# A change to a kernel

A Trainium2 kernel in raw Bass. Each change is traced through the code before it is run; then its result is given, and at the end why.

## The inputs

The reference program's inputs, by name, type and shape:

~~~text
x: float32 [1250, 512]
src: int32 [20000]
dst: int32 [20000]
L0_gnn_W1: float32 [512, 1024]
L0_gnn_b1: float32 [1024]
L0_gnn_W2: float32 [1024, 512]
L0_gnn_b2: float32 [512]
L0_mix_w_qkv: float32 [1536, 512]
L0_mix_w_out: float32 [512, 512]
L0_mix_b_out: float32 [512]
L0_ffn_w_gating: float32 [512, 6]
L0_ffn_gamma: float32 [512]
L0_ffn_w1: float32 [6, 512, 256]
L0_ffn_w2: float32 [6, 256, 512]
~~~

## The kernel

This version passes the check below. Parts that the changes do not touch are left out, as marked.

~~~python
import concourse.bass as bass
from concourse import mybir
from contextlib import ExitStack, contextmanager
class Steps:
    def __init__(self, eng, sem):
        self.eng, self.sem, self.n, self.i, self.per = eng, sem, 0, None, 0
    def mark(self, ins):
        ins.then_inc(self.sem, 1)
        self.n += 1
    def wait(self):
        self.eng.wait_ge(self.sem, self.n if self.i is None else self.i * self.per + self.n)
    def link(self, ins):
        self.mark(ins)
        self.wait()
    @contextmanager
    def loop(self, count, per):
        base = self.n
# ... lines 18 to 23 left out
def gps_layer_kernel(nc, x_d, src_d, dst_d, dstt_d, W1_d, b1_d, W2_d, b2_d, wqkv_d, wout_d, bout_d, wg_d, gamma_d,
                     w1_d, w2_d, out_d, slots_d, yslots_d):
    fp32, fp16, i32, i16 = mybir.dt.float32, mybir.dt.float16, mybir.dt.int32, mybir.dt.int16
    ALU, ACT, AX = mybir.AluOpType, mybir.ActivationFunctionType, mybir.AxisListType
    ds = bass.ds
    N, D = x_d.shape
    H = W1_d.shape[1]
    EX, HE = w1_d.shape[0], w1_d.shape[2]
    B = 125
# ... lines 33 to 43 stand in the diff
    UN = 1.0 / (S6 * S6)
    EPS = 1e-5
    DH = 64
    QS = DH ** -0.5
    TS = 128
    NT = 16
    BIG = 12582912.0
    EXACT = 2048.0
    KTILE = S6 * N
    BDS = 1.0 / (KTILE * 1024.0)
    CXS = 1.0 / (16.0 * N)
    base = 16512
    PP = base
    Q = PP + 50048
    RR = Q + 57344
    S = RR + 20480
    T = S + 20480
    WO = T + 20480
    X = WO + 8192
    MI = X + 20480
    at = [MI]
    def sb(name, shape, dt, off):
        return nc.alloc_sbuf_tensor_at(name, shape, dt, offset=off)
    def misc(name, shape, dt):
        n = mybir.dt.size(dt) if hasattr(mybir.dt, "size") else {fp32: 4, i32: 4, fp16: 2, i16: 2}[dt]
        for s in shape[1:]:
            n *= s
        off = at[0]
        at[0] += (n + 31) // 32 * 32
        assert at[0] <= 229368, name
        return sb(name, shape, dt, off)
    xnT = sb("xnT", [128, KC, 2, N], fp16, PP)
    wqkv = sb("wqkv", [128, KC, 2, 3 * D], fp16, PP + 20032)
# ... lines 77 to 83 stand in the diff
    hTlo = sb("hTlo", [128, HC, N], fp16, Q + 32768)
    ftmp = sb("ftmp", [128, 2, 512], fp32, Q + 52800)
    w1s = sb("w1s", [128, EX * KC * 2 * HE], fp16, Q)
    w2s = sb("w2s", [128, EX * EC * 2 * D], fp16, Q + 24576)
    qf = sb("qf", [128, KC, N], fp32, RR)
    hThi = sb("hThi", [128, HC, N], fp16, RR)
# ... lines 90 to 97 left out
    qq = sb("qq", [128, KC, 2, N], fp16, S)
# ... lines 99 to 103 left out
    acc = sb("acc", [B, NB, D], fp32, T)
    ex = sb("ex", [128, 2, 512], fp32, WO)
    kf = sb("kf", [B, 2, D], fp32, WO + 4096)
    wom = sb("wom", [128, KC, 2, D], fp16, WO)
    xm = sb("xm", [B, 2, D], fp32, WO)
    xet = sb("xet", [B, 2, D], fp32, WO + 4096)
    xv = sb("xv", [B, NB, D], fp32, X)
    xg = sb("xg", [B, NB, 2, D], fp16, X)
    h2 = sb("h2", [B, NB, 2, D], fp16, X)
    xmT = sb("xmT", [128, 2, 512], fp32, Q + 49152)
    xs = sb("xs", [TS, 2, 2, D], fp16, PP)
    xsT = sb("xsT", [128, 2, 2 * KC, TS], fp16, PP + 4096)
    hid = sb("hid", [128, 2, EC * TS], fp32, PP + 8192)
# ... lines 117 to 123 stand in the diff
    onf = misc("onf", [B, 128], fp32)
    onh = misc("onh", [B, 128], fp16)
    zeh = misc("zeh", [B, 128], fp16)
    tri = misc("tri", [B, B], fp16)
    mbd = misc("mbd", [128, 128], fp32)
    key = misc("key", [B, ET], fp32)
# ... lines 130 to 136 left out
    oh16 = misc("oh16", [B, NB * EX], fp16)
    bia = misc("bia", [B, D], fp32)
    wgs = misc("wgs", [128, KC, EX], fp32)
# ... lines 140 to 148 stand in the diff
    mv = misc("mv", [B, NB, 2], fp32)
    rs = misc("rs", [B, NB], fp32)
    rs64 = misc("rs64", [B, NB], fp32)
# ... lines 152 to 158 left out
    eid = misc("eid", [1, 16], i32)
    zrow = sb("zrow", [128, 2 * D], fp16, PP + 44640)
    i_dt = sb("i_dt", [80, 2, B], i32, PP + 46720)
# ... lines 162 to 175 stand in the diff
    hbank = [bank[b][:, :].bitcast(fp16) for b in range(8)]
    uses = [1] * 8
    signals = [1] * 8
    first, told = {}, {}
    def claim(stage, counts, signalled=True):
        for b, n in counts.items():
# ... lines 182 to 198 stand in the diff
    claim("w1", {b: 4 for s in SETS for b in s})
    claim("w2", {4: P2, 5: P2})
    claim("l2", {0: P2, 1: P2})
    claim("xmT", {2: P2, 3: P2})
    claim("gate", {6: P2, 7: P2})
    claim("route", {4: 1, 5: 1})
# ... lines 205 to 207 left out
    ctx = ExitStack()
    with ctx:
        def sem(name):
            return ctx.enter_context(nc.semaphore(name))
        full = [sem(f"bank{b}_written") for b in range(8)]
        free = [sem(f"bank{b}_read") for b in range(8)]
        def can_write(pe, stage, b, k=0):
            pe.wait_ge(free[b], first[stage, b] + k)
        def is_full(eng, stage, b, k=0):
            eng.wait_ge(full[b], k + (told[stage, b] + 1))
        def was_read(eng, stage, b, k=0):
            eng.wait_ge(free[b], k + (first[stage, b] + 1))
        x_in = [sem("x_in0"), sem("x_in1")]
        dt_in, de_in, se_in = sem("dst_tiles_in"), sem("dst_in"), sem("src_in")
        wq_in = [sem(f"wqkv_in{c}") for c in range(KC)]
        small_in, wo_in, bia_in = sem("small_in"), sem("wout_in"), sem("bias_in")
# ... lines 224 to 230 stand in the diff
        wqhi, wqlo = sem("wqkv_hi"), sem("wqkv_lo")
        dsteps, asteps, psteps = sem("vector_step"), sem("scalar_step"), sem("gpsimd_step")
        ranges, counts = sem("tile_ranges"), sem("window_counts")
# ... lines 234 to 236 left out
        eq_free = [sem("exp_q_used0"), sem("exp_q_used1")]
        wohi, wolo = sem("wout_hi"), sem("wout_lo")
        cxhi, cxlo = sem("context_hi"), sem("context_lo")
        mhi, qn_ready, qhi = sem("M_hi"), sem("q_scaled"), sem("q_hi")
        keyed, slots_free, chi = sem("tile_keyed"), sem("ring_slots"), sem("counts_hi")
# ... lines 242 to 265 left out
        def _(sp):
            xh = x_d.rearrange("(t p) f -> p t f", p=B)
            for h in range(2):
                for a, b in HALVES:
                    sp.dma_start(xv[a:b, 5 * h:5 * h + 5, :], xh[a:b, 5 * h:5 * h + 5, :]).then_inc(x_in[h], 16)
            sp.dma_start(i_dt[:, :, :], dstt_d.rearrange("(r p) e -> p r e", p=80)).then_inc(dt_in, 16)
            sp.dma_start(i_de[:, :], dst_d).then_inc(de_in, 16)
            sp.dma_start(i_se[:, :], src_d).then_inc(se_in, 16)
            wq = wqkv_d.rearrange("(c p) n -> p c n", p=128)
            for c in range(KC):
                sp.dma_start(wqst[:, c, :], wq[:, c, :]).then_inc(wq_in[c], 16)
            sp.dma_start(wgs[:, :, :], wg_d.rearrange("(c p) e -> p c e", p=128)).then_inc(small_in, 16)
            sp.dma_start(b1s[:, :], b1_d).then_inc(small_in, 16)
            sp.dma_start(gam[:, :], gamma_d).then_inc(small_in, 16)
            sp.wait_ge(zrow_r, 1)
            sp.dma_start(slots_d.rearrange("(k p) d -> p k d", p=TS),
                         zrow[:, :].rearrange("p (a d) -> p a d", a=1).to_broadcast([TS, NT, 2 * D]))\
                .then_inc(cleared, 16)
# ... lines 284 to 291 stand in the diff
                if n >= 3:
                    sp.wait_ge(glo, n - 2)
                    sp.wait_ge(ghi, n - 2)
                dst = gstage[:, n % 3, :] if n < KC else gstage[:, n % 3, :].rearrange("p (c n) -> p c n", c=2)
                sp.dma_start(dst, w).then_inc(g_in[n % 3], 16)
            for s in SETS:
# ... lines 298 to 301 left out
            for n in range(2 * EX):
                if n >= 5:
                    sp.wait_ge(elo, n - 4)
                    sp.wait_ge(ehi, n - 4)
# ... lines 306 to 308 left out
            sp.wait_ge(scattered, 16 * NB)
            with sp.Fori(0, NT // 2) as k:
                for u in range(2):
                    sp.wait_ge(full[u], k + told["xs", u])
# ... lines 313 to 315 left out
            for h in range(2):
                sp.wait_ge(fin, 5 * h + 5)
                for a, b in HALVES:
                    sp.dma_start(oh[a:b, 5 * h:5 * h + 5, :], acc[a:b, 5 * h:5 * h + 5, :]).then_inc(stored, 16)
            sp.wait_ge(stored, 64)
        @block.gpsimd
# ... lines 322 to 356 stand in the diff
            pool.dma_start(bst[:, :], borow).then_inc(bia_in, 16)
            pool.iota(code[:, :, :], [[0, NB], [-1, EX]], base=EX, channel_multiplier=0,
                      allow_small_or_imprecise_dtypes=True)
            pool.iota(tnum[:, :, :], [[0, EX], [1, NB]], base=0, channel_multiplier=0,
# ... lines 361 to 371 stand in the diff
                    o = n * KC * 2 * HE
                    w = w1s[:, o:o + KC * 2 * HE].rearrange("p (c h n) -> p c h n", c=KC, h=2)
                    f = est[:, n % 5, :].rearrange("p (c n) -> p c n", c=KC)
# ... lines 375 to 378 left out
                pool.tensor_tensor(out=w[:, :, 1, :], in0=f, in1=w[:, :, 0, :], op=ALU.subtract).then_inc(elo, 1)
# ... lines 380 to 382 left out
            for u in range(2):
                pool.wait_ge(xe_h[u], P2)
# ... lines 385 to 388 left out
            for u in range(2):
                pool.wait_ge(y_out[u], 16 * (NT // 2) + 16)
# ... lines 391 to 395 left out
        def _(pe):
            for b in range(8):
                pe.sem_inc(full[b], 1)
                pe.sem_inc(free[b], 1)
            for u in range(2):
                pe.sem_inc(ctx_used[u], 1)
            def split_mm(out, lhs, rhs, start, stop, **kw):
                for n, (a, b) in enumerate(((0, 0), (0, 1), (1, 0))):
                    last = pe.matmul(out, lhs(a), rhs(b), start=start and n == 0, stop=stop and n == 2, **kw)
                return last
            pe.wait_ge(consts, 13)
            with pe.Fori(0, P2) as k:
                for u in range(2):
                    pe.wait_ge(xhi_ready[u], k + 1)
                    pe.wait_ge(xlo_ready[u], k + 2)
                    can_write(pe, "xT", u, k)
                    for c in range(KC):
                        for p in range(2):
                            last = pe.transpose(hbank[u][:, 128 * (2 * c + p):128 * (2 * c + p) + B],
                                                xhl[:, u, p, 128 * c:128 * c + 128], idh[0:B, 0:B])
                    last.then_inc(full[u], 1)
# ... lines 417 to 420 left out
            def kv_block(k, u):
                for z in range(2):
# ... lines 423 to 429 left out
                    last.then_inc(full[b], 1)
            def ctx_block(k, u):
# ... lines 432 to 435 left out
                for p in range(KC):
                    cols = slice(128 * p, 128 * p + 128)
                    split_mm(bank[4][:, cols], lambda h: kv[:, u, 1, h, cols], lambda h: kv[:, u, 0, h, cols],
                             False, False, skip_group_check=True)
                    for h in range(2):
                        last = pe.matmul(bank[5][:, p:p + 1], kv[:, u, 0, h, cols], onh[:, 0:1],
                                         start=False, stop=False, skip_group_check=True)
                last.then_inc(ctx_used[u], 1)
            for b in (4, 5):
                pe.matmul(bank[b][:, 0:1], zeh[:, :], zeh[:, 0:1], start=True, stop=False, skip_group_check=True)
# ... lines 446 to 457 stand in the diff
                ctx_block(k, 0)
                kv_block(k + 1, 0)
                ctx_block(k, 1)
            kv_block(P2 - 1, 1)
            ctx_block(P2 - 1, 0)
            def q_rows(k, u):
                for (a, n), b in zip(CH, SETS[u]):
# ... lines 465 to 468 left out
                    last.then_inc(full[b], 1)
            q_rows(0, 0)
            ctx_block(P2 - 1, 1)
            for b in (4, 5):
                pe.matmul(bank[b][:, 0:1], zeh[:, :], zeh[:, 0:1], start=False, stop=True,
                          skip_group_check=True).then_inc(full[b], 1)
# ... lines 475 to 523 stand in the diff
                    for h, C in enumerate((Chi, Clo)):
                        last = pe.matmul(bank[7][0:B, ds(i, 1)], C[:, a, ds(i * B, B)], onh[:, 0:1],
                                         start=(a == 0 and h == 0), stop=(a == NB - 1 and h == 1))
                return last
            with pe.Fori(0, NB - 1) as i:
                degree(i)
            degree(NB - 1).then_inc(full[7], 1)
            can_write(pe, "deg", 5)
            pe.wait_ge(ind_r, 1)
            pe.matmul(bank[5][0:1, 0:1], large[:, 0:1], onh[:, 0:1], start=True, stop=True).then_inc(full[5], 1)
            pe.wait_ge(diag_r, 1)
            for i in range(NB):
# ... lines 536 to 539 left out
                if i % 4 == 3 or i == NB - 1:
                    last.then_inc(full[b], 1)
            was_read(pe, "deg", 5)
            some_low = pe.value_load(flg[0:1, 0:1], min_val=0, max_val=1)
            for u in range(2):
                pe.wait_ge(xg_h[u], P2)
                pe.wait_ge(xg_l[u], P2 + 1)
            with pe.Fori(0, 2) as k:
                for u in range(2):
                    for (a, n), b in zip(CH, SETS[u]):
                        can_write(pe, "l1", b, k)
                        cols = ds(k * 256 + u * 128, 128)
# ... lines 552 to 563 left out
                        last.then_inc(full[b], 1)
# ... lines 565 to 569 left out
            with pe.Fori(0, HC // 2) as k:
                for u in range(2):
                    for (a, n), b in zip(CH, SETS[u]):
# ... lines 573 to 576 left out
                        last.then_inc(full[b], 1)
# ... lines 578 to 659 left out
            def expert_out(k, u, e):
# ... lines 661 to 667 left out
                last.then_inc(full[6 + u], 1)
# ... lines 669 to 682 left out
        def _(act):
# ... lines 684 to 688 left out
            with act.Fori(0, P2) as k:
                for u in range(2):
                    act.wait_ge(xn_ready[u], k + 1)
                    act.activation(xhl[:, u, 0, :], xnt[:, u, :], ACT.Copy).then_inc(xhi_ready[u], 1)
                for u in range(2):
                    is_full(act, "xT", u, k)
                    act.activation(xnT[:, :, :, ds(k * (2 * B) + u * B, B)].rearrange("p c h n -> p (c h) n"),
                                   hbank[u][:, :].rearrange("p (c n) -> p c n", n=128)[:, :, 0:B], ACT.Copy)\
                        .then_inc(free[u], 1)
            for c in range(KC):
                act.wait_ge(wq_in[c], 16)
                act.activation(wqkv[:, c, 0, :], wqst[:, c, :], ACT.Copy, scale=S6).then_inc(wqhi, 1)
            def k_block(k, u):
# ... lines 702 to 704 left out
                act.activation(kf[:, u, :], bank[2 * u][0:B, :], ACT.Relu, scale=UN).then_inc(free[2 * u], 1)
# ... lines 706 to 710 left out
                act.activation(kv[:, u, 0, 0, :], kf[:, u, :], ACT.Copy, scale=S6).then_inc(khi[u], 1)
# ... lines 712 to 714 left out
            for u in range(2):
                act.wait_ge(klo[u], P2 + 1)
            with act.Fori(0, 2) as k:
                for m in range(6):
                    (a, n), b = CH[m % 3], SETS[m // 3][m % 3]
                    is_full(act, "q", b, k)
                    act.wait_ge(eq_free[m % 2], k * 3 + (m // 2 + 1))
                    act.activation(ex[:, m % 2, 0:n], bank[b][:, 0:n], ACT.Exp, scale=UN * QS)
                    act.activation(qf[:, ds(k * 2 + m // 3, 1), a:a + n],
                                   bank[b][:, 0:n].rearrange("p (a n) -> p a n", a=1), ACT.Relu, scale=UN * QS)\
                        .then_inc(free[b], 1)
            act.wait_ge(wo_in, 16)
            for u in range(2):
                act.wait_ge(eq_free[u], 7)
            act.activation(wom[:, :, 0, :], wost[:, :, :], ACT.Copy, scale=S6).then_inc(wohi, 1)
# ... lines 730 to 749 stand in the diff
                for u in range(2):
                    act.wait_ge(xg_t[u], k + 1)
                    act.activation(xg[:, ds(k * 2 + u, 1), 0, :],
                                   xgt[:, u, :].rearrange("p (a n) -> p a n", a=1), ACT.Copy).then_inc(xg_h[u], 1)
            for b in range(3):
                is_full(act, "dbc", b)
                m = min(4 * B, N - 4 * B * b)
                act.activation(dbc[:, 4 * B * b:4 * B * b + m], bank[b][:, 0:m], ACT.Copy).then_inc(free[b], 1)
            for n in range(KC):
                act.wait_ge(g_in[n % 3], 16 * (n // 3 + 1))
                act.activation(W1s[:, n, 0, :], gstage[:, n % 3, :], ACT.Copy, scale=S6).then_inc(ghi, 1)
# ... lines 761 to 767 left out
            for n in range(KC, KC + HC // 2):
                act.wait_ge(g_in[n % 3], 16 * (n // 3 + 1))
                c = 2 * (n - KC)
                act.activation(W2s[:, c:c + 2, 0, :], gstage[:, n % 3, :].rearrange("p (c n) -> p c n", c=2),
                               ACT.Copy, scale=S6).then_inc(ghi, 1)
# ... lines 773 to 776 left out
            with S_.loop(HC // 2, 2):
                k = S_.i
                for m in range(6):
# ... lines 780 to 784 left out
                    act.activation(ftmp[:, m % 2, 0:n], bank[b][:, 0:n], ACT.Relu, scale=1.0 / S6,
                                   bias=bcur[:, m // 3:m // 3 + 1]).then_inc(free[b], 1)
# ... lines 787 to 790 left out
            with act.Fori(0, P2) as k:
                for u in range(2):
                    i = k * 2 + u
                    is_full(act, "w2", 4 + u, k)
                    act.activation(h2[:, ds(i, 1), 0, :], bank[4 + u][0:B, :].rearrange("p (a n) -> p a n", a=1),
                                   ACT.Copy, scale=dv64[:, ds(i, 1)]).then_inc(h2hi[u], 1)
# ... lines 797 to 843 left out
            def y_tile(k, u):
                is_full(act, "yo", 6 + u, k)
                act.wait_ge(y_out[u], k * 16 + 16)
                act.activation(yv[:, u, :], bank[6 + u][:, :], ACT.Copy, scale=UN).then_inc(free[6 + u], 1)
# ... lines 848 to 864 left out
        def _(dve):
            V = Steps(dve, dsteps)
            dve.sem_inc(slots_free, R)
# ... lines 868 to 879 left out
            dve.reciprocal(rc[:, :], rc[:, :]).then_inc(rc1, 1)
            dve.wait_ge(rs1, 1)
            V.link(dve.tensor_scalar(rs64[:, :], rs[:, :], S6, None, ALU.mult))
            with dve.Fori(0, P2) as k:
                for u in range(2):
                    i = k * 2 + u
                    dve.wait_ge(xlo_ready[u], k + 1)
                    dve.tensor_scalar(xnt[:, u, :], xv[:, ds(i, 1), :].rearrange("p a n -> p (a n)"),
                                      mv[:, ds(i, 1), 0], rs64[:, ds(i, 1)],
                                      ALU.subtract, ALU.mult).then_inc(xn_ready[u], 1)
                for u in range(2):
                    dve.wait_ge(xhi_ready[u], k + 1)
                    dve.wait_ge(full[u], k + told["xT", u])
                    dve.tensor_tensor(xhl[:, u, 1, :], xnt[:, u, :], xhl[:, u, 0, :], ALU.subtract)\
                        .then_inc(xlo_ready[u], 1)
            for c in range(KC):
                dve.wait_ge(wqhi, c + 1)
                dve.scalar_tensor_tensor(wqkv[:, c, 1, :], wqst[:, c, :], S6, wqkv[:, c, 0, :],
                                         ALU.mult, ALU.subtract).then_inc(wqlo, 1)
            dve.wait_ge(consts, 12)
# ... lines 900 to 903 left out
            V.link(dve.tensor_scalar(f_s[:, 1, :], f_s[:, 1, :], BIG, BIG, ALU.add, ALU.subtract))
            V.link(dve.tensor_copy(f_s[:, 2, :], i_de[:, :]))
            V.mark(dve.scalar_tensor_tensor(srb[:, :], f_s[:, 1, :], -float(B), f_s[:, 0, :], ALU.mult, ALU.add))
            V.link(dve.scalar_tensor_tensor(key[:, :], f_s[:, 1, :], float(N), f_s[:, 2, :], ALU.mult, ALU.add))
            dve.wait_ge(dt_in, 16)
# ... lines 909 to 936 stand in the diff
                    .then_inc(kf_ready[u], 1)
                dve.wait_ge(vhi[u], k + 1)
                dve.scalar_tensor_tensor(kv[:, u, 1, 1, :], bank[2 * u + 1][0:B, :], 1.0 / S6, kv[:, u, 1, 0, :],
                                         ALU.mult, ALU.subtract).then_inc(free[2 * u + 1], 1)
                dve.wait_ge(khi[u], k + 1)
                dve.scalar_tensor_tensor(kv[:, u, 0, 1, :], kf[:, u, :], S6, kv[:, u, 0, 0, :],
                                         ALU.mult, ALU.subtract).then_inc(klo[u], 1)
            with dve.Fori(0, P2) as k:
                for u in range(2):
                    k_low(k, u)
                    for s in range(ET // NB):
                        t = k * (2 * ET // NB) + (u * (ET // NB) + s)
                        last = dve.tensor_scalar(oneb[:, ds(t * B, B)], colb[:, :], srb[:, ds(t, 1)], None,
                                                 ALU.is_equal)
                    last.then_inc(onehots, 1)
            is_full(dve, "ctx", 4)
            is_full(dve, "ctx", 5)
            for p in range(KC):
# ... lines 955 to 962 stand in the diff
                    (a, n), b = CH[m % 3], SETS[m // 3][m % 3]
                    was_read(dve, "q", b, k)
                    q = qf[:, ds(k * 2 + m // 3, 1), a:a + n].rearrange("p a n -> p (a n)")
                    dve.scalar_tensor_tensor(q, ex[:, m % 2, 0:n], 1.0, q, ALU.min, ALU.add)\
                        .then_inc(eq_free[m % 2], 1)
            dve.wait_ge(wohi, 1)
            dve.scalar_tensor_tensor(wom[:, :, 1, :], wost[:, :, :], S6, wom[:, :, 0, :], ALU.mult, ALU.subtract)\
# ... lines 970 to 984 stand in the diff
                    dve.tensor_tensor(qq[:, p, 1, a:a + m], qf[:, p, a:a + m], qq[:, p, 0, a:a + m], ALU.subtract)\
# ... lines 986 to 1014 stand in the diff
            was_read(dve, "deg", 7)
            dve.tensor_scalar(large[:, :], dmax[:, :], EXACT, None, ALU.is_gt).then_inc(ind_r, 1)
            dve.wait_ge(dinv_r, 1)
            for i in range(NB):
                last = dve.tensor_scalar(diag[:, i, :], idf[0:B, 0:B], dinv[:, i:i + 1], None, ALU.mult)
# ... lines 1020 to 1023 left out
            dve.tensor_scalar(flg[0:1, 0:1], bank[5][0:1, 0:1], 0.0, None, ALU.is_gt).then_inc(free[5], 1)
            with dve.Fori(0, P2) as k:
                for u in range(2):
                    i = k * 2 + u
                    dve.wait_ge(xg_l[u], k + 1)
                    dve.tensor_scalar(xgt[:, u, :], xv[:, ds(i, 1), :].rearrange("p a n -> p (a n)"),
                                      mv[:, ds(i, 1), 0], rs64[:, ds(i, 1)],
                                      ALU.subtract, ALU.mult).then_inc(xg_t[u], 1)
# ... lines 1032 to 1036 left out
            for n in range(KC):
                dve.wait_ge(ghi, n + 1)
                dve.scalar_tensor_tensor(W1s[:, n, 1, :], gstage[:, n % 3, :], S6, W1s[:, n, 0, :],
                                         ALU.mult, ALU.subtract).then_inc(glo, 1)
            for b in range(3):
                was_read(dve, "dbc", b)
            def y_full(k, m):
# ... lines 1044 to 1046 left out
                dve.tensor_tensor(ftmp[:, m % 2, 0:n], bank[b][:, 0:n], dbc[:, a:a + n], ALU.mult)\
                    .then_inc(free[b], 1)
# ... lines 1049 to 1061 left out
            for n in range(KC, KC + HC // 2):
                dve.wait_ge(ghi, n + 1)
                c = 2 * (n - KC)
                dve.scalar_tensor_tensor(W2s[:, c:c + 2, 1, :], gstage[:, n % 3, :].rearrange("p (c n) -> p c n", c=2),
                                         S6, W2s[:, c:c + 2, 0, :], ALU.mult, ALU.subtract).then_inc(glo, 1)
# ... lines 1067 to 1215 left out
~~~

## The check

Each version is built for the chip and then run in the instruction-level simulator with its race detector on. The run must end, and the outputs must be finite and agree with the reference within bounds. A version can fail by a data race, a semaphore race, a deadlock, NaN or inf, wrong values, a read of memory that it has not written, or a refusal by the build. The simulator fills memory that was never written with NaN and refuses most reads of bytes that still belong to an earlier tile.

## Change 1, to the kernel above

~~~diff
--- before.py
+++ after.py
@@ -33,11 +33,9 @@
     NB = N // B
     KC, HC, EC = D // 128, H // 128, HE // 128
     ET = src_d.shape[1]
-    W = 25
-    JW = B // W
-    NW = N // W
-    WC = NB * W
-    R = 32
+    TT = 2
+    R = 8 // TT
+    WIN = [(0, 4), (4, 4), (8, 2)]
     CH = [(0, 417), (417, 417), (834, 416)]
     P2 = NB // 2
     S6 = 64.0
@@ -77,7 +75,11 @@
     Chi = sb("Chi", [B, NB, N], fp16, PP)
     Clo = sb("Clo", [B, NB, N], fp16, PP + 25024)
     oneb = sb("oneb", [B, ET * B], fp16, Q)
-    ring = sb("ring", [B, R * WC], fp16, Q + 40000)
+    ring = sb("ring", [B, R * TT * N], fp16, RR)
+    colw = sb("colw", [B, NB, B], i16, Q + 44096)
+    strip = sb("strip", [B, 2 * N - B], fp16, Q + 46656)
+    sel = sb("sel", [2 * KC, KC, 128], fp32, Q + 42048)
+    rc8 = sb("rc8", [2 * KC, N], fp32, T + 8192)
     W1s = sb("W1s", [128, KC, 2, H], fp16, Q)
     W2s = sb("W2s", [128, HC, 2, D], fp16, Q + 16384)
     gstage = sb("gstage", [128, 3, 1024], fp32, Q + 32768)
@@ -117,7 +119,6 @@
     hids = sb("hids", [128, 2, 2, EC * TS], fp16, PP + 10240)
     yv = sb("yv", [TS, 2, D], fp32, PP + 12288)
     gat = sb("gat", [B, NB, D], fp32, PP + 16384)
-    colw = misc("colw", [B, NB, W], i16)
     colb = misc("colb", [B, B], i16)
     idh = misc("idh", [128, 128], fp16)
     idf = misc("idf", [128, 128], fp32)
@@ -140,9 +141,9 @@
     b1s = misc("b1s", [128, HC], fp32)
     gam = misc("gam", [128, KC], fp32)
     gm64 = misc("gm64", [128, KC], fp32)
-    negw = misc("negw", [B, NW], fp32)
+    negw = misc("negw", [B, NB], fp32)
     tix = misc("tix", [80, 4], fp32)
-    iow = misc("iow", [80, NW], fp32)
+    iow = misc("iow", [80, NT], fp32)
     tab = misc("tab", [1, 128], i32)
     flg = misc("flg", [1, 4], i32)
     st = misc("st", [B, NB, 6], fp32)
@@ -162,14 +163,14 @@
     i_de = sb("i_de", [B, ET], i32, PP + 46720 + 1024)
     i_se = sb("i_se", [B, ET], i32, PP + 46720 + 1664)
     bst = sb("bst", [B, D], fp32, Q + 40000)
-    mbd_k = sb("mbd_k", [128, KC, 128], fp32, T + 4096)
-    E0 = Q + 40000 + 8192
+    ksum = sb("ksum", [128, KC, 2 * KC], fp32, T + 4096)
+    E0 = Q + 51456
     f_dt = sb("f_dt", [80, 2, B], fp32, E0)
     f_mm = sb("f_mm", [80, 2, 2], fp32, E0 + 1024)
-    f_in = sb("f_in", [80, 3, 2, NW], fp32, E0 + 1088)
-    f_g = sb("f_g", [80, 2, 2, NW], fp32, E0 + 2336)
-    f_e = sb("f_e", [NW, 8], fp32, E0 + 3200)
-    f_tri = sb("f_tri", [NW, NW + 14], fp32, E0 + 3264)
+    f_in = sb("f_in", [80, 3, 2, NB], fp32, E0 + 1088)
+    f_g = sb("f_g", [80, 2, 2, NB], fp32, E0 + 2336)
+    f_e = sb("f_e", [NB, 8], fp32, E0 + 3200)
+    f_tri = sb("f_tri", [NB, NB + 6], fp32, E0 + 3264)
     f_s = sb("f_s", [B, 3, ET], fp32, E0 + 3584)
     rt = sb("rt", [B, 16, NB, EX], fp32, WO)
     bank = [nc.alloc_psum_tensor(f"bank{b}", [128, 512], fp32) for b in range(8)]
@@ -182,17 +183,17 @@
             first[stage, b], told[stage, b] = uses[b], signals[b]
             uses[b] += n
             signals[b] += n * signalled
-    WB = [0, 1, 2, 3, 6]
     SETS = [(0, 1, 2), (3, 6, 7)]
     claim("xT", {0: P2, 1: P2})
     claim("rng", {7: 1, 6: 1})
     claim("kv", {0: P2, 1: P2, 2: P2, 3: P2})
     claim("ctx", {4: 1, 5: 1})
     claim("q", {b: 2 for s in SETS for b in s})
-    claim("M", {0: 2, 1: 2})
+    claim("heads", {0: 1, 1: 1, 2: 1})
+    claim("M", {4: 2, 5: 2})
     claim("den", {b: 2 for s in SETS for b in s})
-    claim("win", {b: NB for b in WB}, signalled=False)
-    claim("mix", {4: NB})
+    claim("win", {b: P2 for s in SETS for b in s})
+    claim("mix", {4: P2, 5: P2})
     claim("deg", {7: 1, 5: 1})
     claim("dbc", {0: 1, 1: 1, 2: 1})
     claim("l1", {b: 2 for s in SETS for b in s})
@@ -224,7 +225,7 @@
         g_in = [sem(f"gcn_weight_in{b}") for b in range(3)]
         e_in = [sem(f"expert_in{b}") for b in range(5)]
         consts = sem("constants")
-        cst0 = sem("constants_cleared")
+        cst0, sel_half = sem("constants_cleared"), sem("heads_one_sided")
         bias_added = sem("bias_added")
         rc1, rs1 = sem("var_reciprocal"), sem("rstd")
         xn_ready, xhi_ready, xlo_ready = ([sem(f"{n}{u}") for u in range(2)] for n in ("xn", "xn_hi", "xn_lo"))
@@ -284,8 +285,9 @@
             sp.wait_ge(wqlo, KC)
             sp.wait_ge(wqhi, KC)
             sp.dma_start(wost[:, :, :], wout_d.rearrange("(c p) n -> p c n", p=128)).then_inc(wo_in, 16)
-            for b in WB:
-                can_write(sp, "win", b, NB)
+            for s in SETS:
+                for b in s:
+                    was_read(sp, "win", b, P2 - 1)
             gw = [W1_d.rearrange("(c p) n -> p c n", p=128)[:, c, :] for c in range(KC)]
             gw += [W2_d.rearrange("(c p) n -> p c n", p=128)[:, 2 * c:2 * c + 2, :] for c in range(HC // 2)]
             for n, w in enumerate(gw):
@@ -322,35 +324,42 @@
         def _(pool):
             S_ = Steps(pool, psteps)
             pool.memset(zrow[:, :], 0.0).then_inc(zrow_r, 1)
-            for t in (idh, idf, zeh):
+            for t in (idh, idf, zeh, strip):
                 pool.memset(t[:, :], 0.0).then_inc(cst0, 1)
-            for t in (onf, onh, tri, mbd):
-                pool.memset(t[:, :], 1.0).then_inc(cst0, 1)
+            for t in (onf, onh, tri, mbd, sel):
+                pool.memset(t[:, :, :] if t is sel else t[:, :], 1.0).then_inc(cst0, 1)
             pool.memset(f_tri[:, :], 1.0).then_inc(cst0, 1)
-            pool.iota(colw[:, :, :], [[N, NB], [1, W]], base=0, channel_multiplier=0).then_inc(consts, 1)
+            pool.iota(colw[:, :, :], [[N, NB], [1, B]], base=0, channel_multiplier=0).then_inc(consts, 1)
             pool.iota(colb[:, :], [[1, B]], base=0, channel_multiplier=0).then_inc(consts, 1)
-            pool.iota(negw[:, :], [[-W, NW]], base=0, channel_multiplier=0,
+            pool.iota(negw[:, :], [[-B, NB]], base=0, channel_multiplier=0,
                       allow_small_or_imprecise_dtypes=True).then_inc(consts, 1)
-            pool.iota(iow[:, :], [[1, NW]], base=0, channel_multiplier=0,
+            pool.iota(iow[:, :], [[1, NT]], base=0, channel_multiplier=0,
                       allow_small_or_imprecise_dtypes=True).then_inc(consts, 1)
             pool.iota(tix[:, 0:2], [[80, 2]], base=1, channel_multiplier=1,
                       allow_small_or_imprecise_dtypes=True).then_inc(consts, 1)
             pool.iota(tix[:, 2:4], [[-80, 2]], base=256, channel_multiplier=-1,
                       allow_small_or_imprecise_dtypes=True).then_inc(consts, 1)
-            pool.wait_ge(cst0, 8)
+            pool.wait_ge(cst0, 10)
             for t, n in ((idh, 128), (idf, 128)):
                 pool.affine_select(out=t[:, :], in_=t[:, :], compare_op=ALU.not_equal, fill=1.0, base=0,
                                    pattern=[[-1, n]], channel_multiplier=1).then_inc(consts, 1)
             pool.affine_select(out=tri[:, :], in_=tri[:, :], compare_op=ALU.is_gt, fill=0.0, base=0,
                                pattern=[[1, B]], channel_multiplier=-1).then_inc(consts, 1)
             pool.affine_select(out=f_tri[:, :], in_=f_tri[:, :], compare_op=ALU.is_gt, fill=0.0, base=0,
-                               pattern=[[1, NW + 14]], channel_multiplier=-1).then_inc(consts, 1)
+                               pattern=[[1, NB + 6]], channel_multiplier=-1).then_inc(consts, 1)
             v = mbd[:, 0:DH]
             pool.affine_select(out=v, in_=v, compare_op=ALU.is_gt, fill=0.0, base=DH,
                                pattern=[[0, DH]], channel_multiplier=-1).then_inc(consts, 1)
             v = mbd[:, DH:128]
             pool.affine_select(out=v, in_=v, compare_op=ALU.is_ge, fill=0.0, base=-DH,
                                pattern=[[0, DH]], channel_multiplier=1).then_inc(consts, 1)
+            pool.affine_select(out=strip[:, N - B:N], in_=strip[:, N - B:N], compare_op=ALU.not_equal, fill=1.0,
+                               base=0, pattern=[[-1, B]], channel_multiplier=1).then_inc(consts, 1)
+            pool.affine_select(out=sel[:, :, :], in_=sel[:, :, :], compare_op=ALU.is_ge, fill=0.0, base=0,
+                               pattern=[[128, KC], [1, 128]], channel_multiplier=-DH).then_inc(sel_half, 1)
+            pool.wait_ge(sel_half, 1)
+            pool.affine_select(out=sel[:, :, :], in_=sel[:, :, :], compare_op=ALU.is_ge, fill=0.0, base=DH - 1,
+                               pattern=[[-128, KC], [-1, 128]], channel_multiplier=DH).then_inc(consts, 1)
             b2row = b2_d.rearrange("(a n) -> a n", a=1).to_broadcast([B, D])
             borow = bout_d.rearrange("(a n) -> a n", a=1).to_broadcast([B, D])
             pool.dma_start(bia[:, :], b2row).then_inc(bia_in, 16)
@@ -361,11 +370,12 @@
                       allow_small_or_imprecise_dtypes=True).then_inc(consts, 1)
             pool.wait_ge(bia_in, 32)
             S_.link(pool.tensor_tensor(out=bia[:, :], in0=bia[:, :], in1=bst[:, :], op=ALU.add))
-            with pool.Fori(0, NB) as i:
-                was_read(pool, "mix", 4, i)
-                a = acc[:, ds(i, 1), :]
-                pool.tensor_tensor(out=a, in0=a, in1=bia[:, :].rearrange("p (a n) -> p a n", a=1), op=ALU.add)\
-                    .then_inc(bias_added, 1)
+            with pool.Fori(0, P2) as i:
+                for u in range(2):
+                    was_read(pool, "mix", 4 + u, i)
+                    a = acc[:, ds(i * 2 + u, 1), :]
+                    pool.tensor_tensor(out=a, in0=a, in1=bia[:, :].rearrange("p (a n) -> p a n", a=1), op=ALU.add)\
+                        .then_inc(bias_added, 1)
             for n in range(2 * EX):
                 pool.wait_ge(ehi, n + 1)
                 if n < EX:
@@ -446,12 +456,12 @@
             kv_block(0, 0)
             pe.wait_ge(ranges, 1)
             for n in range(4):
-                last = pe.transpose(bank[7][0:NW, 80 * n:80 * n + 80],
+                last = pe.transpose(bank[7][0:NB, 80 * n:80 * n + 80],
                                     f_g[:, n // 2, n % 2, :], idf[0:80, 0:80])
             last.then_inc(full[7], 1)
             pe.wait_ge(counts, 1)
-            pe.matmul(bank[6][0:1, 0:NW + 1], f_e[:, 2:3], f_tri[:, 0:NW + 1], start=True, stop=True)
-            pe.matmul(bank[6][0:1, 64:64 + NW], f_e[:, 3:4], idf[0:NW, 0:NW], start=True, stop=True)\
+            pe.matmul(bank[6][0:1, 0:NB + 1], f_e[:, 2:3], f_tri[:, 0:NB + 1], start=True, stop=True)
+            pe.matmul(bank[6][0:1, 64:64 + NB], f_e[:, 3:4], idf[0:NB, 0:NB], start=True, stop=True)\
                 .then_inc(full[6], 1)
             with pe.Fori(0, P2 - 1) as k:
                 kv_block(k, 1)
@@ -475,49 +485,72 @@
             q_rows(0, 1)
             q_rows(1, 0)
             q_rows(1, 1)
+            was_read(pe, "ctx", 5)
+            for m in range(2):
+                pe.wait_ge(eq_free[m], 7)
+            for b, (a, m) in enumerate(CH):
+                can_write(pe, "heads", b)
+                for p in range(KC):
+                    last = pe.matmul(bank[b][0:2 * KC, 0:m], ksum[:, p, :], qf[:, p, a:a + m],
+                                     start=(p == 0), stop=(p == KC - 1))
+                last.then_inc(full[b], 1)
             pe.wait_ge(wohi, 1)
             pe.wait_ge(wolo, 1)
             pe.wait_ge(cxhi, 1)
             pe.wait_ge(cxlo, 1)
             for p in range(KC):
-                b = p % 2
+                b = 4 + p % 2
                 can_write(pe, "M", b, p // 2)
                 split_mm(bank[b][:, :], lambda h: cxs[:, p, h, :], lambda h: wom[:, p, h, :], True, True)\
                     .then_inc(full[b], 1)
-            was_read(pe, "ctx", 5)
             for p in range(KC):
                 for n, ((a, m), b) in enumerate(zip(CH, SETS[p % 2])):
+                    if p == 0:
+                        was_read(pe, "heads", n)
                     can_write(pe, "den", b, p // 2)
-                    pe.matmul(bank[b][:, 0:m], mbd_k[:, p, :], qf[:, p, a:a + m], start=True, stop=True)\
+                    pe.matmul(bank[b][:, 0:m], sel[:, p, :], rc8[:, a:a + m], start=True, stop=True)\
                         .then_inc(full[b], 1)
             pe.wait_ge(onehots, NB)
             was_read(pe, "rng", 6)
-            for b in range(2):
+            def window(a, k, u):
+                s0 = pe.value_load(tab[0:1, ds(a, 1)], min_val=0, max_val=NB * ET)
+                s1 = pe.value_load(tab[0:1, ds(a + 1, 1)], min_val=0, max_val=NB * ET)
+                b0 = pe.value_load(tab[0:1, ds(a + 64, 1)], min_val=0, max_val=ET - TT)
+                for (f, c), b in zip(WIN, SETS[u]):
+                    can_write(pe, "win", b, k)
+                    pe.matmul(bank[b][0:B, 0:c * B], idh[0:B, 0:B], strip[:, ds(a * -B + (N - B + f * B), c * B)],
+                              start=True, stop=False, skip_group_check=True)
+                with pe.Fori(s0, s1) as n:
+                    t = ((n - s0) * TT + b0).with_bounds(min_val=0, max_val=ET - TT)
+                    pe.wait_ge(keyed, n + 1)
+                    ones, dests = oneb[:, ds(t * B, TT * B)], ring[:, ds((n % R) * (TT * N), TT * N)]
+                    for v in range(TT):
+                        for (f, c), b in zip(WIN, SETS[u]):
+                            last = pe.matmul(bank[b][0:B, 0:c * B], ones[:, v * B:v * B + B],
+                                             dests[:, v * N + f * B:v * N + (f + c) * B],
+                                             start=False, stop=False, skip_group_check=True)
+                    last.then_inc(slots_free, 1)
+                for (f, c), b in zip(WIN, SETS[u]):
+                    pe.matmul(bank[b][0:B, 0:1], zeh[0:B, 0:B], zeh[0:B, 0:1], start=False, stop=True,
+                              skip_group_check=True).then_inc(full[b], 1)
+            def mix(a, k, u):
+                can_write(pe, "mix", 4 + u, k)
+                for p in range(KC):
+                    last = split_mm(bank[4 + u][0:B, :], lambda h: qq[:, p, h, ds(a * B, B)],
+                                    lambda h: wom[:, p, h, :], p == 0, p == KC - 1)
+                last.then_inc(full[4 + u], 1)
+            for b in (4, 5):
                 was_read(pe, "M", b, 1)
             for s in SETS:
                 for b in s:
                     was_read(pe, "den", b, 1)
-            with pe.Fori(0, NB) as a:
-                for j, b in enumerate(WB):
-                    s0 = pe.value_load(tab[0:1, ds(a * JW + j, 1)], min_val=0, max_val=NW * ET)
-                    s1 = pe.value_load(tab[0:1, ds(a * JW + (j + 1), 1)], min_val=0, max_val=NW * ET)
-                    b0 = pe.value_load(tab[0:1, ds(a * JW + (64 + j), 1)], min_val=0, max_val=ET - 1)
-                    can_write(pe, "win", b, a)
-                    pe.matmul(bank[b][0:B, ds(a * W, W)], idh[0:B, 0:B], idh[0:B, W * j:W * j + W],
-                              start=True, stop=False, skip_group_check=True)
-                    with pe.Fori(s0, s1) as n:
-                        t = (n - s0 + b0).with_bounds(min_val=0, max_val=ET - 1)
-                        pe.wait_ge(keyed, n + 1)
-                        pe.matmul(bank[b][0:B, 0:WC], oneb[:, ds(t * B, B)], ring[:, ds((n % R) * WC, WC)],
-                                  start=False, stop=False, skip_group_check=True).then_inc(slots_free, 1)
-                can_write(pe, "mix", 4, a)
-                for p in range(KC):
-                    last = split_mm(bank[4][0:B, :], lambda h: qq[:, p, h, ds(a * B, B)],
-                                    lambda h: wom[:, p, h, :], p == 0, p == KC - 1)
-                last.then_inc(full[4], 1)
-            for b in WB:
-                can_write(pe, "win", b, NB)
-            pe.wait_ge(chi, NW)
+            with pe.Fori(0, P2) as k:
+                for u in range(2):
+                    window(k * 2 + u, k, u)
+                    mix(k * 2 + u, k, u)
+            for s in SETS:
+                for b in s:
+                    was_read(pe, "win", b, P2 - 1)
             can_write(pe, "deg", 7)
             def degree(i):
                 for a in range(NB):
@@ -730,20 +763,19 @@
             was_read(act, "ctx", 4)
             act.activation(cxs[:, :, 0, :], cxt[:, :, :], ACT.Copy).then_inc(cxhi, 1)
             for p in range(KC):
-                is_full(act, "M", p % 2, p // 2)
-                act.activation(wom[:, p, 0, :], bank[p % 2][:, :], ACT.Copy, scale=1.0 / 16).then_inc(mhi, 1)
+                is_full(act, "M", 4 + p % 2, p // 2)
+                act.activation(wom[:, p, 0, :], bank[4 + p % 2][:, :], ACT.Copy, scale=1.0 / 16).then_inc(mhi, 1)
             for p in range(KC):
                 for n, (a, m) in enumerate(CH):
                     act.wait_ge(qn_ready, 3 * p + n + 1)
                     act.activation(qq[:, p, 0, a:a + m], qf[:, p, a:a + m], ACT.Copy).then_inc(qhi, 1)
-            was_read(act, "rng", 6)
-            with act.Fori(0, NB) as a:
-                for j, b in enumerate(WB):
-                    s1 = act.value_load(tab[0:1, ds(a * JW + (j + 1), 1)], min_val=0, max_val=NW * ET)
-                    act.wait_ge(slots_free, s1 + R)
-                    act.activation(Chi[:, :, ds(a * B + W * j, W)],
-                                   bank[b][0:B, 0:WC].rearrange("p (a n) -> p a n", n=W), ACT.Copy)\
-                        .then_inc(chi, 1)
+            with act.Fori(0, P2) as k:
+                for u in range(2):
+                    for (f, c), b in zip(WIN, SETS[u]):
+                        is_full(act, "win", b, k)
+                        act.activation(Chi[:, f:f + c, ds(k * (2 * B) + u * B, B)],
+                                       bank[b][0:B, 0:c * B].rearrange("p (a n) -> p a n", n=B), ACT.Copy)\
+                            .then_inc(chi, 1)
             act.wait_ge(deg_rc, 1)
             act.activation(dinv[:, :], rc[:, :], ACT.Sqrt).then_inc(dinv_r, 1)
             with act.Fori(0, P2) as k:
@@ -909,28 +941,32 @@
             V.link(dve.tensor_copy(f_dt[:, :, :], i_dt[:, :, :]))
             V.mark(dve.tensor_reduce(f_mm[:, 0, :], f_dt[:, :, :], AX.X, ALU.min))
             V.link(dve.tensor_reduce(f_mm[:, 1, :], f_dt[:, :, :], AX.X, ALU.max))
-            V.link(dve.tensor_scalar(f_mm[:, :, :], f_mm[:, :, :], 1.0 / W, -0.5 + 0.5 / W, ALU.mult, ALU.add))
+            V.link(dve.tensor_scalar(f_mm[:, :, :], f_mm[:, :, :], 1.0 / B, -0.5 + 0.5 / B, ALU.mult, ALU.add))
             V.link(dve.tensor_scalar(f_mm[:, :, :], f_mm[:, :, :], BIG, BIG, ALU.add, ALU.subtract))
             for r in range(2):
-                V.mark(dve.tensor_scalar(f_in[:, 2, r, :], iow[:, :], f_mm[:, 1, r:r + 1], None, ALU.is_le))
+                V.mark(dve.tensor_scalar(f_in[:, 2, r, :], iow[:, 0:NB], f_mm[:, 1, r:r + 1], None, ALU.is_le))
                 for q in range(2):
-                    V.mark(dve.tensor_scalar(f_in[:, q, r, :], iow[:, :], f_mm[:, 0, r:r + 1],
+                    V.mark(dve.tensor_scalar(f_in[:, q, r, :], iow[:, 0:NB], f_mm[:, 0, r:r + 1],
                                              tix[:, 2 * q + r:2 * q + r + 1], ALU.is_ge, ALU.mult))
             V.wait()
             dve.tensor_tensor(f_g[:, 0, :, :], f_in[:, 0, :, :], f_in[:, 2, :, :], ALU.mult)
             dve.tensor_tensor(f_g[:, 1, :, :], f_in[:, 1, :, :], f_in[:, 2, :, :], ALU.mult).then_inc(ranges, 1)
             is_full(dve, "rng", 7)
-            dve.tensor_reduce(f_e[:, 0:2], bank[7][0:NW, 0:320].rearrange("p (q n) -> p q n", q=2), AX.X, ALU.max)\
+            dve.tensor_reduce(f_e[:, 0:2], bank[7][0:NB, 0:320].rearrange("p (q n) -> p q n", q=2), AX.X, ALU.max)\
                 .then_inc(free[7], 1)
             was_read(dve, "rng", 7)
             V.mark(dve.tensor_scalar(f_e[:, 4:5], f_e[:, 0:1], 1.0, None, ALU.max))
             V.link(dve.tensor_scalar(f_e[:, 5:6], f_e[:, 1:2], -1.0, 256.0, ALU.mult, ALU.add))
             V.link(dve.tensor_scalar(f_e[:, 6:7], f_e[:, 4:5], 1.0, None, ALU.subtract))
             V.link(dve.tensor_tensor(f_e[:, 3:4], f_e[:, 5:6], f_e[:, 6:7], ALU.min))
-            dve.tensor_tensor(f_e[:, 2:3], f_e[:, 4:5], f_e[:, 3:4], ALU.subtract).then_inc(counts, 1)
+            V.link(dve.tensor_tensor(f_e[:, 4:5], f_e[:, 4:5], f_e[:, 3:4], ALU.subtract))
+            V.link(dve.tensor_scalar(f_e[:, 4:5], f_e[:, 4:5], 1.0 / TT, 0.5 - 0.5 / TT, ALU.mult, ALU.add))
+            V.link(dve.tensor_scalar(f_e[:, 2:3], f_e[:, 4:5], BIG, BIG, ALU.add, ALU.subtract))
+            V.link(dve.tensor_scalar(f_e[:, 5:6], f_e[:, 2:3], -float(TT), float(ET), ALU.mult, ALU.add))
+            dve.tensor_tensor(f_e[:, 3:4], f_e[:, 3:4], f_e[:, 5:6], ALU.min).then_inc(counts, 1)
             is_full(dve, "rng", 6)
-            dve.tensor_copy(tab[0:1, 0:NW + 1], bank[6][0:1, 0:NW + 1])
-            dve.tensor_copy(tab[0:1, 64:64 + NW], bank[6][0:1, 64:64 + NW]).then_inc(free[6], 1)
+            dve.tensor_copy(tab[0:1, 0:NB + 1], bank[6][0:1, 0:NB + 1])
+            dve.tensor_copy(tab[0:1, 64:64 + NB], bank[6][0:1, 64:64 + NB]).then_inc(free[6], 1)
             def k_low(k, u):
                 was_read(dve, "kv", 2 * u, k)
                 dve.scalar_tensor_tensor(kf[:, u, :], ex[0:B, u, :], 1.0, kf[:, u, :], ALU.min, ALU.add)\
@@ -955,8 +991,10 @@
                 last = dve.scalar_tensor_tensor(cxt[:, p, :], bank[4][:, 128 * p:128 * p + 128], CXS, mbd[:, :],
                                                 ALU.mult, ALU.mult)
             last.then_inc(free[4], 1)
+            V.link(dve.memset(ksum[:, :, :], 0.0))
             for p in range(KC):
-                last = dve.tensor_scalar(mbd_k[:, p, :], mbd[:, :], bank[5][:, p:p + 1], BDS, ALU.mult, ALU.mult)
+                last = dve.tensor_scalar(ksum[:, p, 2 * p:2 * p + 2], mbd[:, 0:128:DH], bank[5][:, p:p + 1], BDS,
+                                         ALU.mult, ALU.mult)
             last.then_inc(free[5], 1)
             with dve.Fori(0, 2) as k:
                 for m in range(6):
@@ -970,15 +1008,18 @@
                 .then_inc(wolo, 1)
             dve.wait_ge(cxhi, 1)
             dve.tensor_tensor(cxs[:, :, 1, :], cxt[:, :, :], cxs[:, :, 0, :], ALU.subtract).then_inc(cxlo, 1)
+            for b, (a, m) in enumerate(CH):
+                is_full(dve, "heads", b)
+                V.link(dve.tensor_scalar(rc8[:, a:a + m], bank[b][0:2 * KC, 0:m], 1e-8 / (N * 1024.0), None, ALU.add))
+                dve.reciprocal(rc8[:, a:a + m], rc8[:, a:a + m]).then_inc(free[b], 1)
             for p in range(KC):
+                b = 4 + p % 2
                 dve.wait_ge(mhi, p + 1)
-                dve.scalar_tensor_tensor(wom[:, p, 1, :], bank[p % 2][:, :], 1.0 / 16, wom[:, p, 0, :],
-                                         ALU.mult, ALU.subtract).then_inc(free[p % 2], 1)
+                dve.scalar_tensor_tensor(wom[:, p, 1, :], bank[b][:, :], 1.0 / 16, wom[:, p, 0, :],
+                                         ALU.mult, ALU.subtract).then_inc(free[b], 1)
             for p in range(KC):
                 for n, ((a, m), b) in enumerate(zip(CH, SETS[p % 2])):
                     is_full(dve, "den", b, p // 2)
-                    V.link(dve.tensor_scalar(bank[b][:, 0:m], bank[b][:, 0:m], 1e-8 / (N * 1024.0), None, ALU.add))
-                    V.link(dve.reciprocal(bank[b][:, 0:m], bank[b][:, 0:m]))
                     dve.tensor_tensor(qf[:, p, a:a + m], qf[:, p, a:a + m], bank[b][:, 0:m], ALU.mult)\
                         .then_inc(qn_ready, 1)
                     dve.wait_ge(qhi, 3 * p + n + 1)
@@ -986,29 +1027,36 @@
                         .then_inc(free[b], 1)
             was_read(dve, "rng", 6)
             dve.wait_ge(cleared, 16)
-            dve.wait_ge(psteps, 1)
-            def counts_low(a, j):
-                cols = ds(a * B + W * j, W)
-                dve.wait_ge(chi, a * JW + (j + 1))
-                dve.tensor_tensor(Clo[:, :, cols], bank[WB[j]][0:B, 0:WC].rearrange("p (a n) -> p a n", n=W),
-                                  Chi[:, :, cols], ALU.subtract).then_inc(free[WB[j]], 1)
-            with dve.Fori(0, NB) as a:
-                for j in range(JW):
-                    s0 = dve.value_load(tab[0:1, ds(a * JW + j, 1)], min_val=0, max_val=NW * ET)
-                    s1 = dve.value_load(tab[0:1, ds(a * JW + (j + 1), 1)], min_val=0, max_val=NW * ET)
-                    b0 = dve.value_load(tab[0:1, ds(a * JW + (64 + j), 1)], min_val=0, max_val=ET - 1)
-                    with dve.Fori(s0, s1) as n:
-                        t = (n - s0 + b0).with_bounds(min_val=0, max_val=ET - 1)
-                        dve.wait_ge(slots_free, n + 1)
-                        dve.tensor_scalar(ring[:, ds((n % R) * WC, WC)], colw[:, :, :].rearrange("p a n -> p (a n)"),
-                                          key[:, ds(t, 1)], negw[:, ds(a * JW + j, 1)],
-                                          ALU.subtract, ALU.is_equal).then_inc(keyed, 1)
-                    if j:
-                        counts_low(a, j - 1)
-                counts_low(a, JW - 1)
-                is_full(dve, "mix", 4, a)
-                dve.scalar_tensor_tensor(acc[:, ds(a, 1), :], bank[4][0:B, :].rearrange("p (a n) -> p a n", a=1),
-                                         2.0 ** -20, xv[:, ds(a, 1), :], ALU.mult, ALU.add).then_inc(free[4], 1)
+            def window(a):
+                s0 = dve.value_load(tab[0:1, ds(a, 1)], min_val=0, max_val=NB * ET)
+                s1 = dve.value_load(tab[0:1, ds(a + 1, 1)], min_val=0, max_val=NB * ET)
+                b0 = dve.value_load(tab[0:1, ds(a + 64, 1)], min_val=0, max_val=ET - TT)
+                with dve.Fori(s0, s1) as n:
+                    t = ((n - s0) * TT + b0).with_bounds(min_val=0, max_val=ET - TT)
+                    dve.wait_ge(slots_free, n + 1)
+                    keys, dests = key[:, ds(t, TT)], ring[:, ds((n % R) * (TT * N), TT * N)]
+                    for v in range(TT):
+                        last = dve.tensor_scalar(dests[:, v * N:v * N + N], colw[:, :, :].rearrange("p a n -> p (a n)"),
+                                                 keys[:, v:v + 1], negw[:, ds(a, 1)], ALU.subtract, ALU.is_equal)
+                    last.then_inc(keyed, 1)
+            def window_done(a, k, u):
+                for i, ((f, c), b) in enumerate(zip(WIN, SETS[u])):
+                    part = (slice(None), slice(f, f + c), ds(a * B, B))
+                    dve.wait_ge(chi, a * 3 + (i + 1))
+                    dve.tensor_tensor(Clo[part], bank[b][0:B, 0:c * B].rearrange("p (a n) -> p a n", n=B), Chi[part],
+                                      ALU.subtract).then_inc(free[b], 1)
+                is_full(dve, "mix", 4 + u, k)
+                dve.scalar_tensor_tensor(acc[:, ds(a, 1), :], bank[4 + u][0:B, :].rearrange("p (a n) -> p a n", a=1),
+                                         2.0 ** -20, xv[:, ds(a, 1), :], ALU.mult, ALU.add).then_inc(free[4 + u], 1)
+            window(0)
+            with dve.Fori(0, P2 - 1) as k:
+                window(k * 2 + 1)
+                window_done(k * 2, k, 0)
+                window(k * 2 + 2)
+                window_done(k * 2 + 1, k, 1)
+            window(NB - 1)
+            window_done(NB - 2, P2 - 1, 0)
+            window_done(NB - 1, P2 - 1, 1)
             is_full(dve, "deg", 7)
             dve.reciprocal(rc[:, :], bank[7][0:B, 0:NB]).then_inc(deg_rc, 1)
             dve.tensor_reduce(dmax[:, :], bank[7][0:B, 0:NB], AX.X, ALU.max).then_inc(free[7], 1)
~~~

### Trace

1. The hunks, in order.
   - Constants: 25-wide windows become 125-wide (`TT = 2`, `R = 4`, `WIN`).
   - Buffers: `ring` moves to RR. `colw`, `strip` and `sel` enter Q at 44096, 46656 and 42048, and `rc8` enters T+8192. `colw` leaves the misc area, and `negw` and `iow` shrink. `ksum` replaces `mbd_k`, and E0 becomes Q+51456.
   - Claims: "heads" is added on banks 0-2, "M" and "mix" go to banks 4 and 5, and "win" goes to six banks.
   - Semaphores: `sel_half` is added.
   - SP: the wait before the GCN weights becomes `was_read(sp, "win", b, P2 - 1)`.
   - Pool: memsets and selects for `strip` and `sel` are added, `cst0` is awaited at 10, and the bias loop is unrolled by two.
   - PE: the transposes are resized, the heads matmuls are added, den uses `sel` and `rc8`, and the window and mix loops are new.
   - ACT: M reads banks 4 and 5, and the `chi` loop waits on full banks.
   - DVE: the range arithmetic, `ksum`, `rc8`, the den product and the window loop change. `dve.wait_ge(psteps, 1)` is removed.

2. Sizes. The former `ring` offset and `dstt`'s 80 by 2 shape point to ET = 160, so `oneb` takes 160·125·2 = 40000 bytes, Q to Q+40000. Then `bst` ends at 42048, `sel` (4·128·4 = 2048) at 44096, `colw` (2500) at 46596, and `strip` (2375·2 = 4750) at 51406. `f_s` ends at 51456+3584+1920 = 56960, below 57344. `ring` takes 4·2·1250·2 = 20000 bytes, within 20480. No overlap appears among these tenants. The placement of `wqst`, `wost`, `kv` and similar buffers is in lines left out.

3. Does `ring` overwrite a live `qf`, which also sits at RR? DVE's last `qq` low step waits `qhi` up to 12, so ACT's reads are done. The heads matmuls are done at `is_full(dve, "heads", b)`. DVE's own `qf` reads precede `window(0)` with den and `qhi` waits between. This closes on those waits.

4. `cst0`: four zero memsets, five ones memsets and `f_tri` make 10, matching `pool.wait_ge(cst0, 10)`. The two `sel` selects are separated by `sel_half`. The selected band is 64h ≤ 128c+j ≤ 64h+63, which is head h. `ksum[:, p, 2*p:2*p+2]` uses columns 0 and 64 of `mbd`, the two half masks, so the head indices agree.

5. Strip slices: start 1125 + 125f − 125a. With a = 0 and f = 8 this is 2125..2375, and with a = 9 and f = 0 it is 0..500. Both are in bounds. The diagonal 1 lands at column 125a, which gives the self loop.

6. Window counts. DVE keys n after `slots_free` reaches n+1. With the initial 4, n = 4 needs one release, and PE releases after its last matmul on a slot. DVE's order is window 0, window 1, done 0, window 2, done 1. PE's window 2 needs SETS[0] free, which done 0 gives, and done 0's own waits need only PE's window 0, ACT's `chi` = 3 and mix 0. No cycle appears. For a = 9 the last `chi` wait is 30, and ACT makes 3·10.

7. PSUM in the window: a start matmul covers c·125 ≤ 500 columns of its bank, and later matmuls accumulate onto set bits, as the Trainium skill's PSUM page describes for `first_mm`. The closing `zeh` matmul adds zero and raises `full`. ACT reads after `full`, and DVE reads after ACT's `chi`, so the two do not meet on a bank.

8. Does PE wait for `strip` and `sel`? Count `consts` on Pool: `colw` 1, `colb` 2, `negw` 3, `iow` 4, `tix` 5 and 6, `idh` 7, `idf` 8, `tri` 9, `f_tri` 10, `mbd` 11 and 12, `strip` 13, second `sel` select 14, `tnum` 15. Before the change `tnum` was number 13, so `pe.wait_ge(consts, 13)` meant all of them. The line is unchanged and now stops at `strip`. DVE's wait of 12 still covers the same twelve and reads neither new constant.

9. Is `sel` ordered for PE by another route? The reader is `pe.matmul(bank[b][:, 0:m], sel[:, p, :], rc8[:, a:a + m], ...)`. Before it PE waits on `free` of the heads banks (DVE), `wohi`, `wolo`, `cxhi` and `cxlo` (ACT and DVE). For these to carry Pool's step 14, DVE or ACT must have waited on a later Pool event. The printed DVE waits before that point on Pool are `consts` 12 only, and `cleared` follows `zrow_r`, Pool's first instruction. Pool's next signal, `psteps`, is no longer awaited by DVE. So the second select's write of `sel` and PE's read have no edge on the printed lines. In time the select runs early, but only elapsed time separates them.

10. What else went with `dve.wait_ge(psteps, 1)`? It guarded `ring` over `bst` at Q+40000, and `ring` has left. It also carried an edge further: Pool's add reads `bst`, DVE waited, DVE freed the win banks, and SP then loaded `gstage`. `gstage` spans Q+32768 to Q+45056. Slot 1 is 36864..40960 and slot 2 is 40960..45056, both crossing `bst` at 40000..42048. Now SP's `was_read(sp, "win", b, P2 - 1)` reaches DVE, PE and ACT, but not Pool's add. PE's and DVE's win steps do not depend on Pool's add, and Pool's bias loop waits on mix while nothing in win waits on Pool. For n = 0..2 the loop has no `glo` or `ghi` wait. So the load of `gstage` slots 1 and 2 is unordered against Pool's `bst` read. Slot 2 also covers `sel`, whose final select has the same missing edge.

11. Remaining places. `rc8` is written and inverted with a `V.link` between, and PE waits on the heads `free` for all three banks at p = 0. `colw` and `oneb` under `gstage` are read before the last `free` of win. `acc` over `rc8` and `ksum` comes after den is full. These close. The range arithmetic rounds up to pairs and clamps the base to ET − 2n, so t stays at most 158.

12. Forecast: values, counts and bounds look right and no cycle was found. Two pairs of accesses have lost or never had an edge: Pool's last `sel` select against PE's den matmul (wait 13 where 14 is needed), and Pool's `bst` read against SP's `gstage` load. Both are independent of schedule as missing orderings, and the `sel` pair is met first. A data race report is expected. The residual doubt is an edge in lines left out.

Verdict before the run: it fails with a data race (chance of passing: 8 in 100).

### Result

The version failed with a data race.

~~~text
RaceCondition: Single-core race (core 0)
READ(sel_57) without proper synchronization with prior op WRITE(sel_57) which is Pool instruction #31, but this READ is only synchronized with Pool instructions through #29.
Prior Instruction I-297 :  PL TensorScalarAffineSelect wait:S[heads_one_sided]>=1 out=[dt.float32@sel_57_set:[[512, 8], [1, 512]]] in=[R[Pool_zero], dt.float32@sel_57_set:[[512, 8], [1, 512]]] base=63 pattern=[[-128, 4], [-1, 128]] channel_multiplier=64 compare_op=AluOpType.is_ge fill_value=nan  update:S[constants]++1
Current Instruction I-1002 :  PE Matmult wait:S[bank0_read]>=14 out=[dt.float32@bank0_set:[[512, 128], [1, 417]]] in=[dt.float32@rc8_58_set:[[1250, 8], [1, 417]], dt.float32@sel_57_set:[[512, 8], [1, 128]]] start_tensor_calc=True stop_tensor_calc=True tile_size=(32, 128) tile_position=(0, 0)  update:S[bank0_written]++1
~~~

## Trying a fix

Steps 8 and 9 found it: the message's WRITE of sel_57, Pool #31, is the second select, count 14 on `consts`; "through #29" is the strip select at 13, which PE still awaits. Step 10's lost `bst` edge to SP's `gstage` load needs mending too.

~~~diff
--- before.py
+++ after.py
@@ -289,4 +289,5 @@
                 for b in s:
                     was_read(sp, "win", b, P2 - 1)
+            sp.wait_ge(psteps, 1)
             gw = [W1_d.rearrange("(c p) n -> p c n", p=128)[:, c, :] for c in range(KC)]
             gw += [W2_d.rearrange("(c p) n -> p c n", p=128)[:, 2 * c:2 * c + 2, :] for c in range(HC // 2)]
@@ -414,5 +415,5 @@
                     last = pe.matmul(out, lhs(a), rhs(b), start=start and n == 0, stop=stop and n == 2, **kw)
                 return last
-            pe.wait_ge(consts, 13)
+            pe.wait_ge(consts, 15)
             with pe.Fori(0, P2) as k:
                 for u in range(2):
~~~

Waiting for 15 covers both `sel` selects and `tnum`, as 13 once covered every constant. `psteps` at 1 orders Pool's `bst` read before SP loads `gstage`; the add makes the only increment of it, so the count is unambiguous. Neither awaited Pool step depends on PE or on SP's later loads, so no cycle is expected. The main risk is another fault in buffer tenants or constant waits on left-out lines, which this early race would have hidden. Chance of passing: 85 in 100.

The patched version failed with a data race.

~~~text
RaceCondition: Single-core race (core 0)
WRITE(ring_54) without proper synchronization with prior op READ(qf_66) which is DVE instruction #325, but this WRITE is only synchronized with DVE instructions through #324.
Prior Instruction I-5216 : DVE TensorTensor wait:S[q_hi]>=12 out=[dt.float16@qq_76_set+9584:[[10000, 128], [1, 416]]] in=[dt.float32@qf_66_set+4584:[[5000, 128], [1, 416]], dt.float16@qq_76_set+8334:[[10000, 128], [1, 416]]] op=AluOpType.subtract  update:S[bank7_read]++1
[cut]
~~~

### A second try, on top of the first

The run shows the first fault gone, and another that it hid. The prior READ is DVE #325, the last `qq` low step: columns 834..1250 of `qf` at p = 3, waiting `qhi` at 12 and raising `bank7_read`. The WRITE of ring_54 is known only through #324; its own instruction is cut off, but likely it is the first keying in `window(0)`. Change 1 put `ring` at RR over `qf`. Step 3 counted on `qhi` and DVE order, but `qhi` at 12 carries back only `qn_ready` from the product before, #324. No wait covers #325. DVE must await its completion: `bank7_read` after the second den use, `was_read(dve, "den", 7, 1)`, placed before the first window. One wait does, since the message counts DVE instructions as a prefix.

~~~diff
--- before.py
+++ after.py
@@ -1029,4 +1029,5 @@
             was_read(dve, "rng", 6)
             dve.wait_ge(cleared, 16)
+            was_read(dve, "den", 7, 1)
             def window(a):
                 s0 = dve.value_load(tab[0:1, ds(a, 1)], min_val=0, max_val=NB * ET)
~~~

Bank 7 is used by den at p = 1 and p = 3, so k = 1 names the count that #325 completes; the wait then orders all DVE reads of `qf` before `ring` is written. DVE itself raises that count earlier, so it cannot deadlock, and the win increments of `bank7_read` come after the wait. PE's and ACT's `qf` reads were already covered. The window, GCN and expert stages may still hide a further race. Chance of passing: 82 in 100.

The patched version passed the check.

The second run confirms that both reported races are gone; the patched version was not run on a chip. The patch cures them by real order. The threshold 15 is one more than `sel` needs: PE's first transposes, which read `idh` (count 7), now wait for `sel` and `tnum` too. The whole first window's keying now waits for the last `qq` low step, though that step reads bytes 18336 to 20000 from RR, which lie in slot 3 of `ring` (15000 to 20000). The write that can harm them is therefore the keying of n = 3, not the first keying, as the second try guessed. No run tested the `psteps` wait alone, so it is not proven.

## Why change 1 failed

The rule comes from the message and the Trainium skill's big-picture page: engines are independent, and unsynchronised access to one memory is a real hazard. A chip is therefore exposed to the `sel` pair too, though much work separates the two instructions; not run.

The second message adds that the checker does not take DVE's own program order as completion; whether a chip would meet that pair is not shown by these runs. Before the change `ring` lay at Q+40000, clear of `qf`.

The trace in hindsight. The forecast of a data race was right, and steps 8 and 9 decided it. It counted two pairs, however, and missed the one that the next run reported.

Step 3 is false in its last two sentences. It closes `ring` over `qf` with "`qhi` waits between", but the last of those waits precedes a subtraction that itself reads `qf`. The waits on `rng` and `cleared` that follow do not cover it, nor do the first four on `slots_free`, which DVE's own `dve.sem_inc(slots_free, R)` already meets.

Step 10's pair, `bst` against the `gstage` load, is likely real on the printed lines, but neither race message names it, and the patched version orders it. Step 9's "Pool's next signal, `psteps`" skips the `consts` increment of `tnum`, which changes nothing: no printed wait of the failing version reaches 15.

To carry over. When an edit adds producers to a counting semaphore ahead of an existing wait, recount which producer the unchanged threshold now stops at. When a buffer moves, check that a wait or an explicit drain before the first overlapping write covers the completion of every earlier access at the new address; this check asks that of two accesses by DVE too.
